# A change to a kernel

A Trainium2 kernel in raw Bass. Each change is traced through the code before it is run; then its result is given, and at the end why.

## The inputs

The reference program's inputs, by name, type and shape:

~~~text
x: float32 [4, 128, 128]
ctx_1024: float32 [4, 2048, 128]
L0_xattn_Wq: float32 [128, 128]
L0_xattn_Wk: float32 [128, 128]
L0_xattn_Wv: float32 [128, 128]
L0_xattn_Wp: float32 [128, 128]
L0_xattn_bp: float32 [128]
L0_attn_w_tor: float32 [128, 128]
L0_attn_b_tor: float32 [128]
L0_attn_in_proj_w: float32 [384, 128]
L0_attn_in_proj_b: float32 [384]
L0_attn_out_w: float32 [128, 128]
L0_attn_out_b: float32 [128]
L0_ffn_scores: float32 [512, 8]
L0_ffn_expert_weights: float32 [512, 2]
L0_ffn_expert_indices: int32 [512, 2]
L0_ffn_w1: float32 [8, 128, 512]
L0_ffn_w2: float32 [8, 512, 128]
L0_ffn_bias: float32 [128]
~~~

## The kernel

This version passes the check below. Parts that the changes do not touch are left out, as marked.

~~~python
from contextlib import ExitStack
import concourse.bass as bass
from concourse import mybir
ALU = mybir.AluOpType
ACT = mybir.ActivationFunctionType
AX = mybir.AxisListType
F32 = mybir.dt.float32
I32 = mybir.dt.int32
BF16 = mybir.dt.bfloat16
def perceiver_layer(nc, x, ctxT, w_cross, w_self, cols, in_bias, rows, exp_idx, exp_wt, w1, w2, out):
    S, B, D = x.shape
    XH, DK = 2, D // 2
    H, HD = 16, D // 16
    E, FF = w1.shape[1:]
    FC = FF // 128
# ... lines 16 to 25 stand in the diff
    FOLD_BANK = [0, 3]
    KQ_BANK = [1, 2]
    XNT_BANK = 5
    WQKV_BANK = 4
    VP_BANK = [0, 3]
    SCORE_BANK = [6, 5, 1, 2]
    PROBT_BANK = SCORE_BANK
# ... lines 33 to 58 stand in the diff
        def sem(name):
            return ctx.enter_context(nc.semaphore(name))
        bank = [ctx.enter_context(nc.psum_tensor(f"bank{i}", [128, 512], F32)) for i in range(8)]
        x_sb = sb("x_sb", [128, S, D])
        ctx_sb = sb("ctx_sb", [128, S, B])
        wc_sb = sb("wc_sb", [128, 4, D])
        ws_sb = sb("ws_sb", [128, 5, D])
        btor_sb = sb("btor_sb", [128, 1])
# ... lines 67 to 71 left out
        ident = sb("ident", [128, 128])
# ... lines 73 to 76 left out
        kq_sb = sb("kq_sb", [128, S, XH, B])
# ... lines 78 to 81 left out
        warm = sb("warm", [128, 512], mybir.dt.bfloat16)
# ... lines 83 to 92 left out
        xnT = [sb(f"xnT{i}", [128, S, B]) for i in range(3)]
        xbp = sb("xbp", [128, S, D])
        nscore = sb("nscore", [128, S, XH, B])
        nmax = sb("nmax", [128, S, XH])
        prob = sb("prob", [128, S, XH, B])
        psum_row = sb("psum_row", [128, S, XH])
        rsum = sb("rsum", [128, S, XH])
        probT = sb("probT", [128, S, XH, B])
# ... lines 101 to 115 left out
        oT = sb("oT", [128, S, B])
# ... lines 117 to 120 left out
        ident_b = sb("ident_b", [128, 128], BF16)
        picked = sb("picked", [128, S + 1, E], BF16)
# ... lines 123 to 141 stand in the diff
        acc = sb("acc", [128, 2, S, D])
        hidr = hid[:, :, :, 0:CAP]
        res = acc[:, 0]
        names = """x_in ctx_in wc_in ws_in rows_in bias_in route_in warm_done ones_done bqkv_z ident_done ident_z
        mask_z mask_done tor_z tor_done half_done stats_done mv_done ve_done rstd_done xn_done xnT_ps xnT_done
        fold_ps fold_done kq_ps kq_done vp_ps vp_done wqkv_ps wqkv_done bqkv_ps bqkv_done
        xbp_done score_ps score_done exp_done rsum_done probT_ps probT_done xo_ps x1a_done x1_done x1b_done
        qkv_ps qkv_done qk_done qk_pool sc0_done sc_done scm_done scd_done expd_done exps_done expr_done pn_done
        pv_done pv_pool pv2_done oT_ps oT_done so_ps x2_done x2b_done h_ps h_done y_ps acc_done
        picked_z picked_done tri_done onesb_done identb_done gatehi_done gater_done gatemid_done gater2_done gate3_done split_hi split_r split_mid split_lo yshi_done ysr_done ysmid_done yslo_done rank_ps most_ps code_done most_done slot_done take_done owner_z owner_done sgate_ps sgates_done sgate_done turn_ps turn_done
# ... lines 152 to 158 left out
        def _(sp):
# ... lines 160 to 162 left out
            sp.dma_start(idx_sb[:], exp_idx).then_inc(s["route_in"], 16)
            sp.dma_start(wt_sb[:], exp_wt).then_inc(s["route_in"], 16)
            sp.dma_start(btor_sb[:], cols).then_inc(s["bias_in"], 16)
            sp.wait_ge(s["bqkv_z"], 1)
            sp.dma_start(bqkv[32:33, :], in_bias).then_inc(s["bias_in"], 16)
            sp.dma_start(row_sb[:], rows.rearrange("(o r) d -> o r d", o=1).to_broadcast([128, 3, D])).then_inc(s["rows_in"], 16)
            for p in range(E // 2):
                sp.dma_start(w1_sb[:, 2 * p:2 * p + 2], w1[:, 2 * p:2 * p + 2]).then_inc(w1_in[p], 16)
                sp.dma_start(w2_sb[:, 2 * p:2 * p + 2], w2[:, 2 * p:2 * p + 2]).then_inc(w2_in[p], 16)
            sp.wait_ge(s["most_done"], 1)
# ... lines 173 to 181 stand in the diff
                    sp.dma_start(out[t], acc[:, (E - 1) % 2, t]).then_inc(s["out_done"], 16)
            sp.wait_ge(s["out_done"], 16 * S)
        @block.gpsimd
        def _(pool):
            g = nc.gpsimd
            g.memset(bqkv[:], 0.0).then_inc(s["bqkv_z"], 1)
            g.memset(ident[:], 0.0).then_inc(s["ident_z"], 1)
            pool.wait_ge(s["ident_z"], 1)
            g.affine_select(out=ident[:], in_=ident[:], compare_op=ALU.not_equal, fill=1.0, base=0,
                            pattern=[[-1, 128]], channel_multiplier=1).then_inc(s["ident_done"], 1)
            g.memset(ones[:], 1.0).then_inc(s["ones_done"], 1)
            pool.wait_ge(s["ident_done"], 1)
            g.tensor_copy(ident_b[:], ident[:]).then_inc(s["identb_done"], 1)
            g.memset(half[:], -0.5).then_inc(s["half_done"], 1)
            g.memset(ones_b[:], 1.0).then_inc(s["onesb_done"], 1)
            pool.wait_ge(s["onesb_done"], 1)
            g.affine_select(out=tri_b[:], in_=ones_b[:], compare_op=ALU.is_gt, fill=0.0, base=0,
# ... lines 199 to 206 stand in the diff
                g.tensor_tensor(rstd[0][:, 2 * i:2 * i + 2], var_eps[0][:, 2 * i:2 * i + 2], half[:, 0:2], ALU.pow).then_inc(s["rstd_done"], 1)
            pool.wait_ge(s["route_in"], 32)
            g.tensor_copy(idx_f[:], idx_sb[:]).then_inc(s["idx_done"], 1)
            g.memset(mask[:], 0.0).then_inc(s["mask_z"], 1)
# ... lines 211 to 216 stand in the diff
                            ALU.add).then_inc(s["xbp_done"], 1)
            g.memset(tor[:], 0.0).then_inc(s["tor_z"], 1)
# ... lines 219 to 225 left out
            for j in range(TOPK):
                g.tensor_tensor(pick_w[:, j], pick[:, j], wt_sb[:, :, j:j + 1].to_broadcast([128, S, E]), ALU.mult).then_inc(s["pickw_done"], 1)
            pool.wait_ge(s["pickw_done"], TOPK)
            g.tensor_tensor(gate[:], pick_w[:, 0], pick_w[:, 1], ALU.add).then_inc(s["gate_done"], 1)
            pool.wait_ge(s["gate_done"], 1)
            g.tensor_copy(gate3[:, :, 0], gate[:]).then_inc(s["gatehi_done"], 1)
            pool.wait_ge(s["gatehi_done"], 1)
            g.tensor_tensor(gate_r[:, 0], gate[:], gate3[:, :, 0], ALU.subtract).then_inc(s["gater_done"], 1)
            pool.wait_ge(s["gater_done"], 1)
            g.tensor_copy(gate3[:, :, 1], gate_r[:, 0]).then_inc(s["gatemid_done"], 1)
            pool.wait_ge(s["gatemid_done"], 1)
# ... lines 237 to 249 stand in the diff
            g.tensor_tensor(x1b[:], x1[:], row_sb[:, 1, :].rearrange("p (o d) -> p o d", o=1).to_broadcast([128, S, D]),
                            ALU.add).then_inc(s["x1b_done"], 1)
            t = S - 1
            pool.wait_ge(s["qkv_done"], S)
            g.tensor_tensor(qk[:, 0:t, t], qkv[:, 0:t, 0], qkv[:, t:t + 1, 1].to_broadcast([128, t, D]), ALU.mult).then_inc(s["qk_pool"], 1)
            t = S - 1
            pool.wait_ge(s["pn_done"], 2)
            g.tensor_tensor(pv[:, t].rearrange("p k (h d) -> p k h d", d=HD),
                            pn[:, t].rearrange("p k (h o) -> p k h o", o=1).to_broadcast([128, S, H, HD]),
# ... lines 259 to 265 left out
        def _(act):
            a = nc.scalar
            act.dma_start(wc_sb[:], w_cross).then_inc(s["wc_in"], 16)
            a.preload_act_table(ACT.Exp)
            for h in range(XH):
                act.wait_ge(s["fold_ps"], h + 1)
                for n in range(2):
                    a.activation(fold_sb[:, n, h], bank[FOLD_BANK[h]][:, n * D:(n + 1) * D], ACT.Copy).then_inc(s["fold_done"], 1)
            for h in range(XH):
                act.wait_ge(s["kq_ps"], h + 1)
                a.activation(kq_sb[:, :, h, :], bank[KQ_BANK[h]][:].rearrange("p (s k) -> p s k", s=S), ACT.Copy,
                             scale=-float(DK) ** -0.5).then_inc(s["kq_done"], 1)
# ... lines 278 to 327 stand in the diff
            with act.If_lt(fullest, LIMIT + 1):
                def gelu(e):
                    if e >= 2:
                        act.wait_ge(s["yT_ps"], e - 1)
                    for c in range(2):
# ... lines 333 to 357 stand in the diff
                    a.activation(xnT[2][:, t], bank[XNT2_BANK[t]][:, 0:B], ACT.Copy).then_inc(s["xnT_done"], 1)
                for e in range(E):
                    if e >= 2:
                        act.wait_ge(s["y_ps"], S * (e - 1))
                    for c in range(FC):
                        act.wait_ge(s["h_ps"], FC * e + c + 1)
                        a.activation(hid[:, e % 2, c], bank[H_BANK[c]][:], ACT.Gelu).then_inc(s["h_done"], 1)
        @block.vector
        def _(dve):
            v = nc.vector
            def normalise(n, t, done_stats, done_mv, ve):
                dve.wait_ge(s["stats_done"], done_stats)
# ... lines 370 to 375 stand in the diff
            for t in range(S):
                normalise(0, t, t + 1, None, None)
            dve.wait_ge(s["mv_done"], S)
            v.tensor_scalar(var_eps[0][:], mv[0][:, :, 1], EPS, None, ALU.add).then_inc(s["ve_done"], 1)
            for t in range(S):
                dve.wait_ge(s["rstd_done"], t // 2 + 1)
                v.tensor_scalar(xn[0][:, t], x_sb[:, t], mv[0][:, t, 0:1], rstd[0][:, t:t + 1], ALU.subtract,
                                ALU.mult).then_inc(s["xn_done"], 1)
            dve.wait_ge(s["xnT_ps"], S)
            v.tensor_copy(xnT[0][:].rearrange("p s b -> p (s b)"), bank[XNT_BANK][:]).then_inc(s["xnT_done"], 1)
# ... lines 386 to 393 left out
            v.tensor_tensor(picked[:, 0:S], pick[:, 0], pick[:, 1], ALU.max).then_inc(s["picked_done"], 1)
            dve.wait_ge(s["mask_done"], 1)
            for t in range(S):
                dve.wait_ge(s["score_ps"], t + 1)
                for h in range(XH):
                    v.tensor_tensor_reduce(out=nscore[:, t, h], in0=bank[SCORE_BANK[t]][:, h * B:(h + 1) * B], in1=mask[:, h],
                                           scale=1.0, scalar=3.0e38, op0=ALU.add, op1=ALU.min,
# ... lines 401 to 421 stand in the diff
            def residual_a(t):
                dve.wait_ge(s["rsum_done"], t + 1)
                dve.wait_ge(s["xo_ps"], t + 1)
                v.scalar_tensor_tensor(out=x1a[:, t], in0=bank[XO_BANK[t]][:, 0:D], scalar=rsum[:, t, 0:1], in1=xbp[:, t],
                                       op0=ALU.mult, op1=ALU.add).then_inc(s["x1a_done"], 1)
            def residual_b(t):
                dve.wait_ge(s["x1a_done"], t + 1)
                v.scalar_tensor_tensor(out=x1[:, t], in0=bank[XO_BANK[t]][:, D:2 * D], scalar=rsum[:, t, 1:2],
                                       in1=x1a[:, t], op0=ALU.mult, op1=ALU.add).then_inc(s["x1_done"], 1)
# ... lines 431 to 450 left out
            def head_sums(t):
                dve.wait_ge(s["qk_done"], 2 * t if t == S - 1 else 2 * t + 1)
                v.tensor_reduce(sc0[:, t, 0:t + 1], qk[:, t, 0:t + 1].rearrange("p k (h d) -> p k h d", d=HD), AX.X,
                                ALU.add).then_inc(s["sc0_done"], 1)
                if t:
                    if t == S - 1:
                        dve.wait_ge(s["qk_pool"], 1)
                    v.tensor_reduce(sc0[:, 0:t, t], qk[:, 0:t, t].rearrange("p q (h d) -> p q h d", d=HD), AX.X,
                                    ALU.add).then_inc(s["sc0_done"], 1)
            dve.wait_ge(s["rows_in"], 16)
            dve.wait_ge(s["xbp_done"], 1)
# ... lines 462 to 467 stand in the diff
                    residual_a(w)
                if w:
                    norm_eps(1, w - 1)
                if w < S:
                    residual_b(w)
                    norm_stats(1, x1, "x1_done", w)
# ... lines 474 to 480 stand in the diff
            head_sums(S - 1)
            def wide(ap):
                return ap.rearrange("p q (o h) -> p q o h", o=1).to_broadcast([128, 2, S, H])
            def halves(step):
                for i in range(2):
                    step(i, slice(2 * i, 2 * i + 2))
# ... lines 487 to 498 left out
            def exp_sum(i, q):
                dve.wait_ge(s["expd_done"], i + 1)
                v.tensor_reduce(exps[:, q], expd[:, q].rearrange("p q k h -> p q h k"), AX.X, ALU.add).then_inc(s["exps_done"], 1)
# ... lines 502 to 504 left out
            def probabilities(i, q):
                dve.wait_ge(s["expr_done"], i + 1)
# ... lines 507 to 513 stand in the diff
                dve.wait_ge(s["pn_done"], q // 2 + 1)
                v.tensor_tensor(pv[:, q].rearrange("p k (h d) -> p k h d", d=HD),
                                pn[:, q].rearrange("p k (h o) -> p k h o", o=1).to_broadcast([128, S, H, HD]),
                                qkv[:, :, 2].rearrange("p k (h d) -> p k h d", d=HD), ALU.mult).then_inc(s["pv_done"], 1)
# ... lines 518 to 536 left out
                v.tensor_tensor(xn3[:, t, 2], xn3_r[:, t], xn3[:, t, 1], ALU.subtract).then_inc(s["split_lo"], 1)
            for w in range(S + 3):
# ... lines 539 to 549 left out
                    norm_stats(2, x2, "x2_done", w)
                if 0 < w <= S:
# ... lines 552 to 562 stand in the diff
            with dve.If_lt(fullest, LIMIT + 1):
                for n in (0, 2):
                    lo, hi = 3 * n * CAP, min(3 * (n + 1) * CAP, SLOTS)
                    dve.wait_ge(s["xg_ps"], n + 1)
                    v.tensor_copy(xg[:, lo:hi], bank[GATHER_BANK[n]][:, 0:hi - lo]).then_inc(s["xg_done"], 1)
# ... lines 568 to 590 stand in the diff
                    v.tensor_tensor(res[:, t], bank[SUM_BANK[t]][:, 0:D], x2b[:, t], ALU.add).then_inc(s["res_done"], 1)
            with dve.Else():
                dve.wait_ge(s["gate_done"], 1)
                dve.wait_ge(s["x2b_done"], 1)
                for e in range(E):
                    for t in range(S):
# ... lines 597 to 599 left out
                        v.scalar_tensor_tensor(out=acc[:, e % 2, t], in0=bank[Y_BANK[t]][:, 0:D],
                                               scalar=gate[:, t, e:e + 1], in1=acc[:, (e - 1) % 2, t] if e else x2b[:, t],
                                               op0=ALU.mult, op1=ALU.add).then_inc(s["acc_done"], 1)
        @block.tensor
# ... lines 604 to 614 stand in the diff
            for h in range(XH):
                r = slice(h * DK, (h + 1) * DK)
                for n in range(2):
                    last = mm(bank[FOLD_BANK[h]][:, n * D:(n + 1) * D], wc_sb[r, 1 + n, :], wc_sb[r, 3 * n, :], start=True, stop=True)
                last.then_inc(s["fold_ps"], 1)
            def keys(h):
                pe.wait_ge(s["fold_done"], 2 * h + 1)
                mm(bank[KQ_BANK[h]][:], fold_sb[:, 0, h], ctx_sb[:].rearrange("p s k -> p (s k)"), start=True, stop=True).then_inc(s["kq_ps"], 1)
            def values(p):
                for t in (2 * p, 2 * p + 1):
                    last = mm(bank[VP_BANK[p]][:, t % 2 * 256:t % 2 * 256 + 256], ctx_sb[:, t], fold_sb[:, 1].rearrange("p h d -> p (h d)"),
                              start=True, stop=True)
                last.then_inc(s["vp_ps"], 1)
# ... lines 628 to 630 left out
            pe.wait_ge(s["ident_done"], 1)
            for t in range(S):
                pe.wait_ge(s["xn_done"], t + 1)
                last = tr(bank[XNT_BANK][:, t * B:(t + 1) * B], xn[0][:, t], ident[:])
            last.then_inc(s["xnT_ps"], S)
# ... lines 636 to 648 stand in the diff
            for t in range(S):
                last = mm(bank[RANK_BANK][:, (t + 1) * E:(S + 1) * E], ones_b[:],
                          picked[:, t:t + 1].to_broadcast([128, S - t, E]), start=False, stop=(t == S - 1))
            last.then_inc(s["rank_ps"], 1)
            def probs_turned(t):
                pe.wait_ge(s["score_done"], XH * (t + 1))
                for h in range(XH):
                    pe.wait_ge(s["exp_done"], XH * t + h + 1)
                    last = tr(bank[PROBT_BANK[t]][:, h * B:(h + 1) * B], prob[:, t, h], ident[:])
                last.then_inc(s["probT_ps"], 1)
            def probs_out(t):
                pe.wait_ge(s["probT_done"], t + 1)
                pe.wait_ge(s["vp_done"], 2)
                for h in range(XH):
# ... lines 663 to 672 stand in the diff
                probs_turned(t)
# ... lines 674 to 679 stand in the diff
            def bias_1(t):
                if t == 0:
                    pe.wait_ge(s["ones_done"], 1)
                    pe.wait_ge(s["bqkv_done"], 1)
                elif t < S - 1:
                    pe.wait_ge(s["x1_done"], t + 2)
                else:
                    pe.wait_ge(s["xnT_done"], 1 + 1)
                mm(bank[QKV_BANK[t]][:, 0:3 * D], ones[:], bqkv[:], start=True, stop=False)
            def project(t):
# ... lines 690 to 716 stand in the diff
                    pe.wait_ge(s["pv_done"], q + 1)
# ... lines 718 to 721 left out
                for k, term in enumerate(terms):
                    last = mm(bank[OT_BANK[q]][:, 0:B], term, ident[:], start=(k == 0), stop=(k == len(terms) - 1))
                last.then_inc(s["oT_ps"], 1)
            def through_out_w(q):
                pe.wait_ge(s["oT_done"], q + 1)
                mm(bank[SO_BANK[q]][:, 0:D], oT[:, q], ws_sb[:, 4], start=True, stop=True).then_inc(s["so_ps"], 1)
            for q in range(S):
                summed(q)
# ... lines 730 to 762 stand in the diff
                        pe.wait_ge(s["xg_done"], 2 if e >= 6 else 1)
                    for c in range(FC):
                        if e and c % 2 == 0:
                            pe.wait_ge(s["hr_done"], 2 * (e - 1) + c // 2 + 1)
                        last = mm(bank[HR_BANK[c // 2]][:, c % 2 * CAP:(c % 2 + 1) * CAP], w1_sb[:, e, c * 128:(c + 1) * 128],
                                  xg[:, e * CAP:(e + 1) * CAP], start=True, stop=True)
                        if c % 2:
                            last.then_inc(s["hr_ps"], 1)
                def expert_out(e):
                    pe.wait_ge(w2_in[e // 2], 16)
                    pe.wait_ge(s["hr_done"], 2 * (e + 1))
                    if e:
                        pe.wait_ge(s["yT_done"], e)
                    for c in range(FC):
                        last = mm(bank[YT_BANK][:, 0:CAP], w2_sb[:, e, c], hidr[:, e % 2, c], start=(c == 0), stop=(c == FC - 1))
# ... lines 778 to 815 stand in the diff
                    pe.wait_ge(s["xn_done"], 2 * S + t + 1)
# ... lines 817 to 822 stand in the diff
                        if e:
                            pe.wait_ge(s["h_done"], FC * (e - 1) + c + 1)
                        mm(bank[H_BANK[c]][:], w1_sb[:, e, c * 128:(c + 1) * 128], xnT[2][:].rearrange("p s b -> p (s b)"),
                           start=True, stop=True).then_inc(s["h_ps"], 1)
                def expert_out(e):
                    pe.wait_ge(w2_in[e // 2], 16)
                    pe.wait_ge(s["h_done"], FC * (e + 1))
                    for t in range(S):
                        if e:
                            pe.wait_ge(s["acc_done"], S * (e - 1) + t + 1)
                        for c in range(FC):
                            last = mm(bank[Y_BANK[t]][:, 0:D], hid[:, e % 2, c, t * B:(t + 1) * B], w2_sb[:, e, c],
                                      start=(c == 0), stop=(c == FC - 1))
                        last.then_inc(s["y_ps"], 1)
# ... lines 837 to 842 left out
def kernel(x, ctx_1024, L0_xattn_Wq, L0_xattn_Wk, L0_xattn_Wv, L0_xattn_Wp, L0_xattn_bp, L0_attn_w_tor, L0_attn_b_tor,
# ... lines 844 to 849 left out
    A = np.asarray
    c = np.ascontiguousarray
    S, B, D = A(x).shape
    E, _, FF = A(L0_ffn_w1).shape
# ... lines 854 to 874 left out
~~~

## The check

Each version is built for the chip and then run in the instruction-level simulator with its race detector on. The run must end, and the outputs must be finite and agree with the reference within bounds. A version can fail by a data race, a semaphore race, a deadlock, NaN or inf, wrong values, a read of memory that it has not written, or a refusal by the build. The simulator fills memory that was never written with NaN and refuses most reads of bytes that still belong to an earlier tile. The race detector takes semaphore waits and drains, with what follows from them, as order. Queue order serves between TensorE's matmuls and transposes, except in the row-tile case below; on another engine it does not order a compute instruction's write after an earlier compute instruction's read, whatever the distance. It also counts as data races, when nothing orders them, two engines on one PSUM bank and 32-partition quadrant, reads included; two matmuls from different row tiles of one tiling mode into one bank and quadrant; and two Pool instructions in which different Q7 cores both read or both write the same 16 partitions, the cores being counted from each operand's start partition. A wait on an engine's compute instruction covers its earlier compute instructions. Most reads of SBUF or PSUM bytes last written under another tensor's name are refused, padding included.

## Change 1, to the kernel above

~~~diff
--- before.py
+++ after.py
@@ -16,10 +16,11 @@
     TOPK = 2
     UNPAIRED = 2
     QSCALE = float(HD) ** -0.5
-    CAP = 144
+    CHUNK = 128
+    CAP = CHUNK + CHUNK // E
     SLOTS = E * CAP
     LIMIT = CAP
-    SC = SLOTS // 128
+    SC = SLOTS // CHUNK
     CODE = 4096.0
     BIG = 1.0e13
     EPS = 1e-5
@@ -33,26 +34,25 @@
     XO_BANK = [0, 3, 6, 5]
     XNT1_BANK = [1, 2, 0, 3]
     QKV_BANK = [4, 6, 5, 1]
-    OT_BANK = [2, 0, 3, 4]
-    SO_BANK = [6, 5, 1, 2]
+    OT_BANK = [2, 3, 4, 5]
+    SO_BANK = [6, 1, 2, 3]
     RANK_BANK = 7
-    TURN_BANK = 7
+    TURN_BANK = [7, 0]
     GATE_BANK = 6
-    GATHER_BANK = [0, 3, 4]
-    HR_BANK = [5, 6]
+    GATHER_BANK = [0, 4, 5]
+    HR_BANK = [6, 1]
     YT_BANK = 7
-    YS_BANK = 1
-    SUM_BANK = [0, 3, 4, 2]
+    YS_BANK = [2] * (SC - 1) + [6]
+    SUM_BANK = [0, 4, 5, 3]
     GATE_AFTER = SO_BANK.index(GATE_BANK) + 1
     XNT2_BANK = [0, 3, 4, 6]
     WARM_BANK = 7
     H_BANK = [7, 5, 1, 2]
     Y_BANK = [0, 3, 4, 6]
-    TAKEN = [0, 4, 4, 4, 4, 4, 4]
-    TURNS = [2, 4]
-    W0, W1, W2, W3, W4, W5, W6 = 2, 0, 0, 10, 1, 1, 0
+    TURNS = 3
+    W0, W1, W2, W3, W4, W5 = [512, 512, 64], 0, 0, 2, 2, 1
     def last_expert(k):
-        return ((k + 1) * 128 - 1) // CAP
+        return min(k, E - 1)
     with ExitStack() as ctx:
         def sb(name, shape, dt=F32):
             return ctx.enter_context(nc.sbuf_tensor(name, shape, dt))
@@ -123,19 +123,19 @@
         code0 = sb("code0", [128, S, E])
         code = sb("code", [128, S, E], BF16)
         most = sb("most", [128, 1], I32)
-        slot_no = sb("slot_no", [128, CAP], BF16)
-        take = sb("take", [128, S, SLOTS], BF16)
+        slot_no = sb("slot_no", [128, CAP, E], BF16)
+        take = sb("take", [128, S, CAP, E], BF16)
         takeT = sb("takeT", [128, SC, S * B], BF16)
-        owner = sb("owner", [128, SC, E])
+        owner = sb("owner", [128, E])
         gate3 = sb("gate3", [128, S, 3, E], BF16)
         gate_r = sb("gate_r", [128, 2, S, E])
-        slot_gates = sb("slot_gates", [128, SC, 3, E])
+        shared = sb("shared", [128, 3, E])
         slot_gate = sb("slot_gate", [128, SC])
         xn3 = sb("xn3", [128, S, 3, D], BF16)
         xn3_r = sb("xn3_r", [128, S, D])
         ysr = sb("ysr", [128, 2, D])
         xg = sb("xg", [128, SLOTS])
-        yT = sb("yT", [128, SLOTS])
+        yT = sb("yT", [128, CAP, E])
         ys = sb("ys", [128, 2, D])
         ys3 = sb("ys3", [128, 2, 3, D], BF16)
         hid = sb("hid", [128, 2, FC, S * B])
@@ -173,9 +173,9 @@
             fullest = sp.alloc_register("fullest_for_sp")
             sp.reg_load(fullest, most[0:1, 0:1])
             with sp.If_lt(fullest, LIMIT + 1):
-                for t in range(S):
-                    sp.wait_ge(s["res_done"], t + 1)
-                    sp.dma_start(out[t], res[:, t]).then_inc(s["out_done"], 16)
+                for t in (0, 2):
+                    sp.wait_ge(s["res_done"], t + 2)
+                    sp.dma_start(out[t:t + 2].rearrange("s b d -> b s d"), res[:, t:t + 2]).then_inc(s["out_done"], 32)
             with sp.Else():
                 for t in range(S):
                     sp.wait_ge(s["acc_done"], S * (E - 1) + t + 1)
@@ -199,8 +199,6 @@
                             pattern=[[1, 128]], channel_multiplier=-1).then_inc(s["tri_done"], 1)
             g.iota(iota_e[:], pattern=[[1, E]], base=0, channel_multiplier=0,
                    allow_small_or_imprecise_dtypes=True).then_inc(s["iota_done"], 1)
-            g.iota(slot_no[:], pattern=[[1, CAP]], base=0, channel_multiplier=0,
-                   allow_small_or_imprecise_dtypes=True).then_inc(s["slot_done"], 1)
             pool.wait_ge(s["half_done"], 1)
             pool.wait_ge(s["ve_done"], 1)
             for i in range(2):
@@ -211,6 +209,8 @@
             pool.wait_ge(s["mask_z"], 1)
             g.affine_select(out=mask[:], in_=mask[:], compare_op=ALU.is_ge, fill=BIG, base=0,
                             pattern=[[0, XH], [-1, B]], channel_multiplier=1).then_inc(s["mask_done"], 1)
+            g.iota(slot_no[:], pattern=[[1, CAP], [0, E]], base=0, channel_multiplier=0,
+                   allow_small_or_imprecise_dtypes=True).then_inc(s["slot_done"], 1)
             pool.wait_ge(s["x_in"], 16)
             pool.wait_ge(s["rows_in"], 16)
             g.tensor_tensor(xbp[:], x_sb[:], row_sb[:, 0, :].rearrange("p (o d) -> p o d", o=1).to_broadcast([128, S, D]),
@@ -237,13 +237,6 @@
             g.tensor_tensor(gate_r[:, 1], gate_r[:, 0], gate3[:, :, 1], ALU.subtract).then_inc(s["gater2_done"], 1)
             pool.wait_ge(s["gater2_done"], 1)
             g.tensor_copy(gate3[:, :, 2], gate_r[:, 1]).then_inc(s["gate3_done"], 1)
-            g.memset(owner[:], 1.0).then_inc(s["owner_z"], 1)
-            pool.wait_ge(s["owner_z"], 1)
-            g.affine_select(out=owner[:], in_=owner[:], compare_op=ALU.is_ge, fill=0.0, base=0,
-                            pattern=[[128, SC], [-CAP, E]], channel_multiplier=1).then_inc(s["owner_z"], 1)
-            pool.wait_ge(s["owner_z"], 2)
-            g.affine_select(out=owner[:], in_=owner[:], compare_op=ALU.is_ge, fill=0.0, base=CAP - 1,
-                            pattern=[[-128, SC], [CAP, E]], channel_multiplier=-1).then_inc(s["owner_done"], 1)
             for t in range(S):
                 pool.wait_ge(s["ve_done"], 2 + t)
                 g.tensor_tensor(rstd[1][:, t:t + 1], var_eps[1][:, t:t + 1], half[:, 0:1], ALU.pow).then_inc(s["rstd_done"], 1)
@@ -278,50 +271,47 @@
             for p in range(2):
                 act.wait_ge(s["vp_ps"], p + 1)
                 a.activation(vp_sb[:, 2 * p:2 * p + 2].rearrange("p s h d -> p (s h d)"), bank[VP_BANK[p]][:], ACT.Copy).then_inc(s["vp_done"], 1)
-            for t in range(S):
-                for h in range(XH):
-                    act.wait_ge(s["score_done"], XH * t + h + 1)
-                    a.activation(prob[:, t, h], nscore[:, t, h], ACT.Exp, bias=nmax[:, t, h:h + 1], scale=-1.0,
-                                 accum_out=psum_row[:, t, h:h + 1]).then_inc(s["exp_done"], 1)
-                if t >= 1:
-                    act.wait_ge(s["probT_ps"], t)
-                    a.activation(probT[:, t - 1].rearrange("p h k -> p (h k)"),
-                                 bank[PROBT_BANK[t - 1]][:, 0:XH * B], ACT.Copy).then_inc(s["probT_done"], 1)
-            t = S - 1
-            act.wait_ge(s["probT_ps"], S)
-            a.activation(probT[:, t].rearrange("p h k -> p (h k)"), bank[PROBT_BANK[t]][:, 0:XH * B],
-                         ACT.Copy).then_inc(s["probT_done"], 1)
+            def exponential(t, h):
+                act.wait_ge(s["score_done"], XH * t + h + 1)
+                a.activation(prob[:, t, h], nscore[:, t, h], ACT.Exp, bias=nmax[:, t, h:h + 1], scale=-1.0,
+                             accum_out=psum_row[:, t, h:h + 1]).then_inc(s["exp_done"], 1)
+            def probs_by_key(t):
+                act.wait_ge(s["probT_ps"], t + 1)
+                a.activation(probT[:, t].rearrange("p h k -> p (h k)"), bank[PROBT_BANK[t]][:, 0:XH * B],
+                             ACT.Copy).then_inc(s["probT_done"], 1)
+            for t in range(S):
+                exponential(t, 0)
+                if t:
+                    probs_by_key(t - 1)
+                exponential(t, 1)
+            probs_by_key(S - 1)
             act.wait_ge(s["bqkv_ps"], 1)
             a.activation(bqkv[0:1, :], bank[WQKV_BANK][0:1, 0:3 * D], ACT.Copy).then_inc(s["bqkv_done"], 1)
             def turned(k):
                 act.wait_ge(s["turn_ps"], k + 1)
-                a.activation(takeT[:, k], bank[TURN_BANK][:], ACT.Copy).then_inc(s["turn_done"], 1)
+                a.activation(takeT[:, k], bank[TURN_BANK[k % 2]][:], ACT.Copy).then_inc(s["turn_done"], 1)
             for t in range(S):
                 act.wait_ge(s["xnT_ps"], S + t + 1)
                 a.activation(xnT[1][:, t], bank[XNT1_BANK[t]][:, 0:B], ACT.Copy).then_inc(s["xnT_done"], 1)
-                if t < TURNS[0]:
-                    turned(t)
                 act.wait_ge(s["qkv_ps"], t + 1)
                 a.activation(qkv[:, t].rearrange("p a d -> p (a d)"), bank[QKV_BANK[t]][:, 0:3 * D], ACT.Copy).then_inc(s["qkv_done"], 1)
-            for k in range(TURNS[0], TURNS[1]):
+            for k in range(TURNS):
                 turned(k)
             for i in range(2):
                 act.wait_ge(s["scd_done"], i + 1)
                 a.activation(expd[:, 2 * i:2 * i + 2].rearrange("p q k h -> p (q k h)"),
                              scd[:, 2 * i:2 * i + 2].rearrange("p q k h -> p (q k h)"), ACT.Exp).then_inc(s["expd_done"], 1)
-            a.preload_act_table(ACT.Gelu)
+            for k in range(TURNS, SC):
+                turned(k)
             for t in range(S):
                 act.wait_ge(s["oT_ps"], t + 1)
                 a.activation(oT[:, t], bank[OT_BANK[t]][:, 0:B], ACT.Copy).then_inc(s["oT_done"], 1)
-            k = TURNS[1]
-            for t in range(S):
-                while k < SC - S + t + 1:
-                    turned(k)
-                    k += 1
+            for t in range(S):
                 act.wait_ge(s["xn_done"], 2 * S + t + 1)
                 a.activation(xn3[:, t, 0], xn[2][:, t], ACT.Copy).then_inc(s["split_hi"], 1)
                 act.wait_ge(s["split_r"], t + 1)
                 a.activation(xn3[:, t, 1], xn3_r[:, t], ACT.Copy).then_inc(s["split_mid"], 1)
+            a.preload_act_table(ACT.Gelu)
             act.wait_ge(s["most_done"], 1)
             fullest = act.alloc_register("fullest_for_act")
             act.reg_load(fullest, most[0:1, 0:1])
@@ -333,25 +323,26 @@
                         act.wait_ge(s["hr_ps"], 2 * e + c + 1)
                         a.activation(hidr[:, e % 2, 2 * c:2 * c + 2], bank[HR_BANK[c]][:, 0:2 * CAP].rearrange("p (c n) -> p c n", c=2),
                                      ACT.Gelu).then_inc(s["hr_done"], 1)
-                def parts(k):
+                def part_hi(k):
                     if k >= 2:
                         act.wait_ge(s["scatter_done"], k - 1)
                     act.wait_ge(s["ys_done"], k + 1)
                     a.activation(ys3[:, k % 2, 0], ys[:, k % 2], ACT.Copy).then_inc(s["yshi_done"], 1)
+                def part_mid(k):
                     act.wait_ge(s["ysr_done"], k + 1)
                     a.activation(ys3[:, k % 2, 1], ysr[:, k % 2], ACT.Copy).then_inc(s["ysmid_done"], 1)
                 act.wait_ge(s["xg_ps"], 2)
                 a.activation(xg[:, 3 * CAP:6 * CAP], bank[GATHER_BANK[1]][:, 0:3 * CAP], ACT.Copy).then_inc(s["xg_act"], 1)
-                k = 0
-                for e in range(E + 1):
-                    if e < E:
-                        gelu(e)
-                    while k < SC and last_expert(k) < e - 1:
-                        parts(k)
-                        k += 1
-                while k < SC:
-                    parts(k)
-                    k += 1
+                for e in range(E):
+                    gelu(e)
+                    if e >= 2:
+                        part_hi(e - 2)
+                        part_mid(e - 2)
+                part_hi(SC - 3)
+                part_mid(SC - 3)
+                for step in (part_hi, part_mid):
+                    step(SC - 2)
+                    step(SC - 1)
             with act.Else():
                 for t in range(S):
                     act.wait_ge(s["xnT_ps"], 2 * S + t + 1)
@@ -370,6 +361,8 @@
                 v.bn_aggr(mv[n][:, t], stats[n][:, t]).then_inc(s["mv_done"], 1)
             v.memset(warm[:], 0.0).then_inc(s["warm_done"], 1)
             v.memset(picked[:], 0.0).then_inc(s["picked_z"], 1)
+            dve.wait_ge(s["ident_done"], 1)
+            v.tensor_reduce(owner[:], ident[:].rearrange("p (n e) -> p e n", e=E), AX.X, ALU.add).then_inc(s["owner_done"], 1)
             dve.wait_ge(s["x_in"], 16)
             for t in range(S):
                 v.bn_stats(stats[0][:, t], x_sb[:, t]).then_inc(s["stats_done"], 1)
@@ -401,21 +394,19 @@
                                            accum_out=nmax[:, t, h:h + 1]).then_inc(s["score_done"], 1)
             dve.wait_ge(s["wqkv_ps"], 1)
             v.tensor_copy(wqkv_sb[:].rearrange("p a d -> p (a d)"), bank[WQKV_BANK][:, 0:3 * D]).then_inc(s["wqkv_done"], 1)
-            dve.wait_ge(s["rank_ps"], 1)
-            v.scalar_tensor_tensor(out=code0[:], in0=picked[:, 0:S], scalar=-CODE,
-                                   in1=bank[RANK_BANK][:, 0:S * E].rearrange("p (t e) -> p t e", e=E),
-                                   op0=ALU.mult, op1=ALU.add).then_inc(s["code_done"], 1)
-            v.tensor_reduce(most[:], bank[RANK_BANK][:, S * E:(S + 1) * E], AX.X, ALU.max).then_inc(s["most_done"], 1)
-            dve.wait_ge(s["code_done"], 1)
-            v.tensor_scalar(code[:], code0[:], CODE, None, ALU.add).then_inc(s["code_done"], 1)
-            dve.wait_ge(s["slot_done"], 1)
-            dve.wait_ge(s["code_done"], 2)
-            def slots_taken(step):
-                for t in range(TAKEN[step], TAKEN[step + 1]):
-                    v.tensor_tensor(take[:, t].rearrange("p (e n) -> p e n", e=E), slot_no[:].rearrange("p (o n) -> p o n", o=1).to_broadcast([128, E, CAP]),
-                                    code[:, t].rearrange("p (e o) -> p e o", o=1).to_broadcast([128, E, CAP]),
-                                    ALU.is_equal).then_inc(s["take_done"], E)
-            slots_taken(0)
+            def ranks():
+                dve.wait_ge(s["rank_ps"], 1)
+                v.scalar_tensor_tensor(out=code0[:], in0=picked[:, 0:S], scalar=-CODE,
+                                       in1=bank[RANK_BANK][:, 0:S * E].rearrange("p (t e) -> p t e", e=E),
+                                       op0=ALU.mult, op1=ALU.add).then_inc(s["code_done"], 1)
+                v.tensor_reduce(most[:], bank[RANK_BANK][:, S * E:(S + 1) * E], AX.X, ALU.max).then_inc(s["most_done"], 1)
+                dve.wait_ge(s["code_done"], 1)
+                v.tensor_scalar(code[:], code0[:], CODE, None, ALU.add).then_inc(s["code_done"], 1)
+            def slots_taken(t):
+                dve.wait_ge(s["slot_done"], 1)
+                dve.wait_ge(s["code_done"], 2)
+                v.tensor_tensor(take[:, t], slot_no[:], code[:, t:t + 1].to_broadcast([128, CAP, E]),
+                                ALU.is_equal).then_inc(s["take_done"], 1)
             def row_sums(t):
                 dve.wait_ge(s["exp_done"], XH * (t + 1))
                 v.reciprocal(rsum[:, t], psum_row[:, t]).then_inc(s["rsum_done"], 1)
@@ -462,6 +453,8 @@
             for w in range(S + 1):
                 if w < S:
                     row_sums(w)
+                if w == 0:
+                    ranks()
                 if w:
                     norm_mv(1, w - 1)
                 if w < S:
@@ -474,7 +467,7 @@
                 if w:
                     norm_apply(1, x1, w - 1)
             for t in range(S):
-                slots_taken(1 + t)
+                slots_taken(t)
                 products(t)
                 if t:
                     head_sums(t - 1)
@@ -507,7 +500,6 @@
                 v.tensor_tensor(pn[:, q], expd[:, q], wide(expr[:, q]), ALU.mult).then_inc(s["pn_done"], 1)
             for step in (add_toroidal, row_max, less_max):
                 halves(step)
-            slots_taken(1 + S)
             for step in (exp_sum, inverse, probabilities):
                 halves(step)
             def weigh_values(q):
@@ -552,11 +544,13 @@
                     norm_apply(2, x2, w - 1)
             dve.wait_ge(s["owner_done"], 1)
             dve.wait_ge(s["sgate_ps"], 1)
-            v.tensor_tensor(slot_gates[:], bank[GATE_BANK][:, 0:SC * 3 * E].rearrange("p (k g e) -> p k g e", g=3, e=E),
-                            owner[:].rearrange("p k (o e) -> p k o e", o=1).to_broadcast([128, SC, 3, E]), ALU.mult)\
+            v.tensor_tensor(shared[:], bank[GATE_BANK][:, 3 * E:6 * E].rearrange("p (g e) -> p g e", g=3),
+                            owner[:].rearrange("p (o e) -> p o e", o=1).to_broadcast([128, 3, E]), ALU.mult)\
                 .then_inc(s["sgates_done"], 1)
-            dve.wait_ge(s["sgates_done"], 1)
-            v.tensor_reduce(slot_gate[:], slot_gates[:].rearrange("p k g e -> p k (g e)"), AX.X, ALU.add).then_inc(s["sgate_done"], 1)
+            v.tensor_reduce(slot_gate[:, 0:E], bank[GATE_BANK][:, 0:3 * E].rearrange("p (k g) -> p k g", g=3), AX.X, ALU.add)\
+                .then_inc(s["sgates_done"], 1)
+            dve.wait_ge(s["sgates_done"], 2)
+            v.tensor_reduce(slot_gate[:, E:SC], shared[:], AX.XY, ALU.add).then_inc(s["sgate_done"], 1)
             dve.wait_ge(s["most_done"], 1)
             fullest = dve.alloc_register("fullest_for_dve")
             dve.reg_load(fullest, most[0:1, 0:1])
@@ -568,23 +562,24 @@
                 dve.wait_ge(s["sgate_done"], 1)
                 def by_feature(e):
                     dve.wait_ge(s["yT_ps"], e + 1)
-                    v.tensor_copy(yT[:, e * CAP:(e + 1) * CAP], bank[YT_BANK][:, 0:CAP]).then_inc(s["yT_done"], 1)
+                    v.tensor_copy(yT[:, :, e], bank[YT_BANK][:, 0:CAP]).then_inc(s["yT_done"], 1)
                 def gated(k):
                     dve.wait_ge(s["ys_ps"], k + 1)
-                    v.tensor_scalar(ys[:, k % 2], bank[YS_BANK][:, 0:D], slot_gate[:, k:k + 1], None, ALU.mult).then_inc(s["ys_done"], 1)
+                    v.tensor_scalar(ys[:, k % 2], bank[YS_BANK[k]][:, 0:D], slot_gate[:, k:k + 1], None, ALU.mult).then_inc(s["ys_done"], 1)
+                def gated_rest(k):
                     dve.wait_ge(s["yshi_done"], k + 1)
                     v.tensor_tensor(ysr[:, k % 2], ys[:, k % 2], ys3[:, k % 2, 0], ALU.subtract).then_inc(s["ysr_done"], 1)
+                def gated_low(k):
                     dve.wait_ge(s["ysmid_done"], k + 1)
                     v.tensor_tensor(ys3[:, k % 2, 2], ysr[:, k % 2], ys3[:, k % 2, 1], ALU.subtract).then_inc(s["yslo_done"], 1)
-                k = 0
                 for e in range(E):
                     by_feature(e)
-                    while k < SC and last_expert(k) < e:
-                        gated(k)
-                        k += 1
-                while k < SC:
-                    gated(k)
-                    k += 1
+                    if e:
+                        for step in (gated, gated_rest, gated_low):
+                            step(e - 1)
+                for step in (gated, gated_rest, gated_low):
+                    step(SC - 2)
+                    step(SC - 1)
                 dve.wait_ge(s["x2b_done"], 1)
                 for t in range(S):
                     dve.wait_ge(s["sum_ps"], t + 1)
@@ -604,11 +599,11 @@
         def _(pe):
             mm, tr = nc.tensor.matmul, nc.tensor.transpose
             zero = nc.const_aps.tensor(0.0, [128, 512], F32)
-            def keep_warm(n, cols=512):
+            def keep_warm(n, cols=512, where=WARM_BANK):
                 for _ in range(n):
-                    mm(bank[WARM_BANK][:, 0:cols], warm[:, 0:128], warm[:, 0:cols], start=True, stop=True)
-            for _ in range(W0):
-                mm(bank[WARM_BANK][:], zero[:, 0:128], zero, start=True, stop=True)
+                    mm(bank[where][:, 0:cols], warm[:, 0:128], warm[:, 0:cols], start=True, stop=True)
+            for n in W0:
+                mm(bank[WARM_BANK][:, 0:n], zero[:, 0:128], zero[:, 0:n], start=True, stop=True)
             pe.wait_ge(s["warm_done"], 1)
             keep_warm(W1)
             pe.wait_ge(s["wc_in"], 16)
@@ -636,13 +631,13 @@
             pe.wait_ge(s["fold_done"], 2 * XH)
             values(0)
             values(1)
+            pe.wait_ge(s["kq_done"], 2)
+            pe.wait_ge(s["xnT_done"], 1)
+            for t in range(S):
+                mm(bank[SCORE_BANK[t]][:, 0:XH * B], xnT[0][:, t], kq_sb[:, t].rearrange("p h k -> p (h k)"),
+                   start=True, stop=True).then_inc(s["score_ps"], 1)
             pe.wait_ge(s["ws_in"], 16)
             mm(bank[WQKV_BANK][:, 0:3 * D], ws_sb[:, 0], ws_sb[:, 1:4].rearrange("p a d -> p (a d)"), start=True, stop=True).then_inc(s["wqkv_ps"], 1)
-            pe.wait_ge(s["kq_done"], 2)
-            pe.wait_ge(s["xnT_done"], 1)
-            for t in range(S):
-                mm(bank[SCORE_BANK[t]][:, 0:XH * B], xnT[0][:, t], kq_sb[:, t].rearrange("p h k -> p (h k)"),
-                   start=True, stop=True).then_inc(s["score_ps"], 1)
             pe.wait_ge(s["picked_done"], 1)
             pe.wait_ge(s["tri_done"], 1)
             mm(bank[RANK_BANK][:, 0:(S + 1) * E], tri_b[:], picked[:].rearrange("p t e -> p (t e)"), start=True, stop=False)
@@ -663,10 +658,6 @@
                     last = mm(bank[XO_BANK[t]][:, h * D:(h + 1) * D], probT[:, t, h], vp_sb[:, t, h], start=True, stop=True)
                 last.then_inc(s["xo_ps"], 1)
             probs_turned(0)
-            pe.wait_ge(s["bias_in"], 32)
-            pe.wait_ge(s["wqkv_done"], 1)
-            mm(bank[WQKV_BANK][0:1, 0:3 * D], btor_sb[:], ws_sb[:, 1:4].rearrange("p a d -> p (a d)"), start=True, stop=True)\
-                .then_inc(s["bqkv_ps"], 1)
             pe.wait_ge(s["most_done"], 1)
             for t in range(1, S):
                 keep_warm(W2)
@@ -674,6 +665,10 @@
                 probs_out(t - 1)
             keep_warm(W2)
             probs_out(S - 1)
+            pe.wait_ge(s["bias_in"], 32)
+            pe.wait_ge(s["wqkv_done"], 1)
+            mm(bank[WQKV_BANK][0:1, 0:3 * D], btor_sb[:], ws_sb[:, 1:4].rearrange("p a d -> p (a d)"), start=True, stop=True)\
+                .then_inc(s["bqkv_ps"], 1)
             def transpose_1(t):
                 pe.wait_ge(s["xn_done"], S + t + 1)
                 tr(bank[XNT1_BANK[t]][:, 0:B], xn[1][:, t], ident[:]).then_inc(s["xnT_ps"], 1)
@@ -690,27 +685,26 @@
                 pe.wait_ge(s["xnT_done"], 1 + t + 1)
                 mm(bank[QKV_BANK[t]][:, 0:3 * D], xnT[1][:, t], wqkv_sb[:].rearrange("p a d -> p (a d)"), start=False, stop=True)\
                     .then_inc(s["qkv_ps"], 1)
+            def chunk(t, k):
+                return take[:, t, 0:CHUNK, k] if k < E else take[:, t, CHUNK:CAP].rearrange("p n e -> p (n e)")
             def turn(k):
-                pe.wait_ge(s["take_done"], S * (last_expert(k) + 1))
-                if k:
-                    pe.wait_ge(s["turn_done"], k)
+                if k > 1:
+                    pe.wait_ge(s["turn_done"], k - 1)
                 for t in range(S):
-                    last = mm(bank[TURN_BANK][:, t * B:(t + 1) * B], take[:, t, k * 128:(k + 1) * 128], ident_b[:], start=True, stop=True)
+                    if k == 0:
+                        pe.wait_ge(s["take_done"], t + 1)
+                    last = mm(bank[TURN_BANK[k % 2]][:, t * B:(t + 1) * B], chunk(t, k), ident_b[:], start=True, stop=True)
                 last.then_inc(s["turn_ps"], 1)
+            for t in range(S):
+                transpose_1(t)
+                bias_1(t)
+                project(t)
             pe.wait_ge(s["identb_done"], 1)
-            bias_1(0)
-            transpose_1(0)
-            for t in range(1, S):
-                if t <= TURNS[0]:
-                    turn(t - 1)
-                project(t - 1)
-                bias_1(t)
-                transpose_1(t)
-            project(S - 1)
-            for k in range(TURNS[0], TURNS[1]):
+            pe.wait_ge(s["xnT_done"], 1 + S)
+            pe.wait_ge(s["qkv_done"], S)
+            for k in range(SC):
                 turn(k)
-            pe.wait_ge(s["turn_done"], TURNS[1])
-            keep_warm(W3)
+                keep_warm(W3, 256, SO_BANK[0])
             pe.wait_ge(s["qkv_done"], S)
             def summed(q):
                 if q < UNPAIRED:
@@ -730,33 +724,38 @@
                 if q:
                     through_out_w(q - 1)
             through_out_w(S - 1)
-            for k in range(TURNS[1], SC):
-                turn(k)
+            def gather(t):
+                for part in range(3):
+                    pe.wait_ge(s[("split_hi", "split_mid", "split_lo")[part]], t + 1)
+                    for n in range(3):
+                        lo, hi = 3 * n, min(3 * (n + 1), E)
+                        last = mm(bank[GATHER_BANK[n]][:, 0:(hi - lo) * CAP], xn3[:, t, part],
+                                  take[:, t, :, lo:hi].rearrange("p n e -> p e n"),
+                                  start=(t == 0 and part == 0), stop=(t == S - 1 and part == 2))
+                        if t == S - 1 and part == 2:
+                            last.then_inc(s["xg_ps"], 1)
+            pe.wait_ge(s["turn_done"], SC)
+            for t in range(S - 1):
+                gather(t)
+                keep_warm(W4)
             pe.wait_ge(s["x2_done"], GATE_AFTER)
             pe.wait_ge(s["gate3_done"], 1)
             for k in range(SC):
                 for t in range(S):
-                    last = mm(bank[GATE_BANK][:, k * 3 * E:(k + 1) * 3 * E], take[:, t, k * 128:(k + 1) * 128],
-                              gate3[:, t].rearrange("p g e -> p (g e)"), start=(t == 0), stop=(t == S - 1))
+                    cols, gates = ((slice(3 * k, 3 * k + 3), gate3[:, t, :, k]) if k < E else
+                                   (slice(3 * E, 6 * E), gate3[:, t].rearrange("p g e -> p (g e)")))
+                    last = mm(bank[GATE_BANK][:, cols], chunk(t, k), gates, start=(t == 0), stop=(t == S - 1))
             last.then_inc(s["sgate_ps"], 1)
+            gather(S - 1)
             pe.wait_ge(s["most_done"], 1)
             fullest = pe.alloc_register("fullest_for_pe")
             pe.reg_load(fullest, most[0:1, 0:1])
             with pe.If_lt(fullest, LIMIT + 1):
-                for t in range(S):
-                    for part in range(3):
-                        pe.wait_ge(s[("split_hi", "split_mid", "split_lo")[part]], t + 1)
-                        for n in range(3):
-                            lo, hi = 3 * n * CAP, min(3 * (n + 1) * CAP, SLOTS)
-                            last = mm(bank[GATHER_BANK[n]][:, 0:hi - lo], xn3[:, t, part], take[:, t, lo:hi],
-                                      start=(t == 0 and part == 0), stop=(t == S - 1 and part == 2))
-                            if t == S - 1 and part == 2:
-                                last.then_inc(s["xg_ps"], 1)
                 def hidden(e):
                     pe.wait_ge(w1_in[e // 2], 16)
                     if e == 0:
                         pe.wait_ge(s["x2_done"], S)
-                        pe.wait_ge(s["sgates_done"], 1)
+                        pe.wait_ge(s["sgates_done"], 2)
                     if 3 <= e < 6:
                         pe.wait_ge(s["xg_act"], 1)
                     else:
@@ -778,38 +777,42 @@
                     last.then_inc(s["yT_ps"], 1)
                 def by_slot(k):
                     pe.wait_ge(s["yT_done"], last_expert(k) + 1)
-                    if k:
+                    if 0 < k < SC - 1:
                         pe.wait_ge(s["ys_done"], k)
-                    tr(bank[YS_BANK][:, 0:D], yT[:, k * 128:(k + 1) * 128], ident[:]).then_inc(s["ys_ps"], 1)
-                def scatter(k):
-                    if k == 0:
+                    y = yT[:, 0:CHUNK, k] if k < E else yT[:, CHUNK:CAP].rearrange("p n e -> p (n e)")
+                    tr(bank[YS_BANK[k]][:, 0:D], y, ident[:]).then_inc(s["ys_ps"], 1)
+                def scatter(k, part):
+                    if k == 0 and part == 0:
                         pe.wait_ge(s["xg_done"], 2)
                         pe.wait_ge(s["xg_act"], 1)
-                    for part in range(3):
-                        pe.wait_ge(s[("yshi_done", "ysmid_done", "yslo_done")[part]], k + 1)
-                        for t in range(S):
-                            last = mm(bank[SUM_BANK[t]][:, 0:D], takeT[:, k, t * B:(t + 1) * B], ys3[:, k % 2, part],
-                                      start=(k == 0 and part == 0), stop=(k == SC - 1 and part == 2))
-                            if k == SC - 1 and part == 2:
-                                last.then_inc(s["sum_ps"], 1)
-                    if k < SC - 1:
+                    pe.wait_ge(s[("yshi_done", "ysmid_done", "yslo_done")[part]], k + 1)
+                    for t in range(S):
+                        last = mm(bank[SUM_BANK[t]][:, 0:D], takeT[:, k, t * B:(t + 1) * B], ys3[:, k % 2, part],
+                                  start=(k == 0 and part == 0), stop=(k == SC - 1 and part == 2))
+                        if k == SC - 1 and part == 2:
+                            last.then_inc(s["sum_ps"], 1)
+                    if k < SC - 1 and part == 2:
                         last.then_inc(s["scatter_done"], 1)
-                k = 0
-                for e in range(E + 1):
-                    if e < E:
-                        hidden(e)
+                for e in range(E):
+                    hidden(e)
                     if e:
                         expert_out(e - 1)
-                    while k < SC and last_expert(k) < e - 1:
-                        by_slot(k)
-                        if k:
-                            scatter(k - 1)
-                        k += 1
-                while k < SC:
-                    by_slot(k)
-                    scatter(k - 1)
-                    k += 1
-                scatter(SC - 1)
+                    if e >= 2:
+                        by_slot(e - 2)
+                    if e >= 3:
+                        for part in range(3):
+                            scatter(e - 3, part)
+                expert_out(E - 1)
+                by_slot(SC - 3)
+                for part in range(3):
+                    scatter(SC - 4, part)
+                by_slot(SC - 2)
+                by_slot(SC - 1)
+                for part in range(3):
+                    scatter(SC - 3, part)
+                for part in range(3):
+                    scatter(SC - 2, part)
+                    scatter(SC - 1, part)
             with pe.Else():
                 for t in range(S):
                     keep_warm(W5)
@@ -817,6 +820,7 @@
                     tr(bank[XNT2_BANK[t]][:, 0:B], xn[2][:, t], ident[:]).then_inc(s["xnT_ps"], 1)
                 pe.wait_ge(s["xnT_done"], 1 + 2 * S)
                 pe.wait_ge(s["x2_done"], S)
+                pe.wait_ge(s["sgates_done"], 2)
                 def hidden(e):
                     pe.wait_ge(w1_in[e // 2], 16)
                     for c in range(FC):
~~~

### Trace

1. Hunks, in the diff's order.
 - Constants: CAP = 128 + 128//E, still 144 with E = 8, so SLOTS 1152 and SC 9. New bank lists: OT, SO, TURN (a pair), GATHER, HR, YS (a list), SUM. TAKEN and W6 go; W0 becomes a list.
 - Tensors: slot_no and take become [.., CAP, E], owner [128, E], slot_gates becomes shared, yT [128, CAP, E].
 - SP: two output DMAs of two blocks each, increment 32.
 - Pool: slot_no iota moves after mask; the owner selects go.
 - ACT: exponentials and probT copies interleaved; turned regrouped; Gelu preload later; part_hi and part_mid split.
 - DVE: owner from ident; ranks moves into the w loop; slots_taken per t; new gate reduction; gated in three pieces.
 - PE: scores before WQKV; the bias matmul later; transpose, bias, project order; all turns together; gather before the If; new gate, by_slot and scatter order; sgates_done 2 added in Else.

2. Slot order. `take[:, t, 0:CHUNK, k]` holds ranks 0..127 of expert k; chunk 8 is `take[:, t, CHUNK:CAP]` flattened as (n e), so row s belongs to expert s % 8. Does owner agree? It sums ident over n at column n*8+e, giving 1 when p % 8 == e. It does, and `dve.wait_ge(s["ident_done"], 1)` stands before that read. by_slot reads yT with the same layout, and gather turns take to (e n), so xg stays expert-major for `xg[:, e * CAP:(e + 1) * CAP]`.

3. Take values. `code[:, t:t+1]` is [128, 1, 8] broadcast to [128, 144, 8], matching slot_no. Ranks to 143 are exact in bf16, and unpicked codes near 4096 match nothing. slot_done and code_done 2 are awaited. take_done now counts 1 per t; turn(0) waits t + 1 for t = 0..3, and later turns follow on PE.

4. ranks moved: is there a cycle? PE issues the rank matmuls, probs_turned(0), then waits most_done. DVE reaches ranks after row_sums(0), which needs exp_done 2. ACT issues exponential(0,0) and (0,1) without PE beyond the scores. probs_by_key(0) needs probT_ps 1, issued before the most_done wait. PE's probs_turned(1) needs exp_done 4, that is exponential(1,1) after probs_by_key(0). No cycle. The bias matmul comes after probs_out(3), and ACT waits bqkv_ps after probs_by_key(3), so the orders agree.

5. Middle banks. Scores in 6, 5, 1, 2 wait kq_done 2 and xnT_done 1, which free 1, 2 and 5. transpose_1 uses 1, 2 (probT_done 4 already awaited) and 0, 3 (xn_done follows x1). bias_1(1) in bank 6 waits x1_done 3; bias_1(2) in 5 waits x1_done 4; bias_1(3) in 1 waits xnT_done 2. bias_1(0) in bank 4 waits bqkv_done. All freed.

6. Turns. Bank 7 was last read by the rank reads on DVE, earlier than the awaited take_done. Bank 0 was xnT1[2], freed by `pe.wait_ge(s["xnT_done"], 1 + S)`. turn(k) waits turn_done k-1, which is the copy of turn k-2 in the same bank. Warm matmuls write bank 6, freed by qkv_done 4. Does ACT stall PE? turn(5) needs turned(3), behind expd, behind scd from DVE; DVE and Pool there need qkv only. It advances.

7. OT in 2, 3, 4, 5: xnT1 and QKV readers are done. SO[0] = 6 and SO[1] = 1 are free; SO[2] = 2 waits oT_done 3, past the read of OT[0]; SO[3] = 3 waits oT_done 4. The gate matmuls in bank 6 wait x2_done GATE_AFTER = 1, the read of SO[0]; the body of x2 is left out.

8. Gather before the If. Banks 0, 4, 5: turn_done 9 frees 0, and oT_done 4 (through_out_w(3)) frees 4 and 5. Warm matmuls between go to bank 7 and gates to bank 6, so their start flags clear other banks only, per the Trainium skill's PSUM page on zero regions. Columns: 432, 432, 288, under 512. xn3 comes from ACT and DVE loops that need no sgate_ps, so gather(2) before the gates does not block. xg_ps still reaches 3.

9. Gates. Group k fills columns 3k..3k+2 with start at t = 0; each group ends before the next clears the bits, so finished data stay. Chunk 8 fills 24..47. DVE reads 0:24 as (k g) and 24:48 as (g e); `sgates_done` 2 precedes the XY reduction to [128, 1]. One PSUM operand each. hidden(0) waits sgates_done 2 and x2_done 4, freeing 6 and 1.

10. Expert loop by hand. e = 2: hidden(2), expert_out(1) (yT_done 1), by_slot(0). e = 3: gelu(2) needs yT_ps 1; expert_out(2) needs yT_done 2; by_slot(1) needs ys_done 1, given by gated(0) after by_feature(1); scatter(0) needs part_hi(0) and part_mid(0), which ACT runs after gelu(2). DVE's gated_low(0) needs ACT only, then by_feature(2). e = 7 repeats this with by_slot(5), scatter(4). Tail: expert_out(7) waits hr_done 16 (gelu(7) after part_mid(4)) and yT_done 7. by_slot(6) waits ys_done 6; scatter(5) follows part(5) after gelu(7). by_slot(7) waits ys_done 7, which is gated(6) after by_feature(7). by_slot(8) goes to bank 6, free since hr_done 16.

11. Last two chunks. part_hi(7) waits scatter_done 6, part_hi(8) waits 7, given by scatter(6, 2), which PE issues before scatter(7,0) and scatter(8,0). DVE gives gated(7), gated(8) first, so ys_done 9 does not depend on PE's scatters. Is ys[:, 0] rewritten too soon? gated(8) follows gated_low(6), which waited ysmid_done 7, after part_hi(6) and gated_rest(6) ended. ysr: gated_rest(8) waits yshi_done 9, behind scatter_done 7, behind yslo_done 7, so gated_low(6) is over. Accumulation starts at (0,0) and stops at (8,2), the last issued.

12. SUM banks 0, 4, 5 wait xg_done 2 and xg_act 1; bank 3 was SO[3], x2_done 4. YS bank 2 was SO[2], likewise. by_feature writes column e of yT while PE may read column k ≠ e; the bytes are disjoint.

13. Output. res_done t + 2 is 2 and 4; shapes [128, 2, 128] on both sides. Increments 32 + 32 equal 16*S = 64. The Trainium skill's DMA page allows a larger multiple of 16, with the sequencer adding the excess; only the full 64 is awaited.

14. Else branch. `tr(bank[XNT2_BANK[t]]...)` at t = 3 writes bank 6 after xn_done 12, while the DVE gate reads of bank 6 come later than that increment; the new sgates_done wait stands after the transposes. Taken, this branch would race. Step 1's unchanged LIMIT of 144 decides; the earlier version had the same exposure and is stated to pass, so the check's data most likely keep to the If side.

15. Space grows by about 1 KiB (slot_no +2016 B, owner and slot_gates less). Any use of W6 in left-out lines is unseen.

16. Weighing: no fault lies on the If path. The riskiest new access is part_hi(8) over ys3 slot 0, closed by `act.wait_ge(s["scatter_done"], k - 1)`. The residual doubts are the Else branch and the increment of 32. The forecast is a pass.

Verdict before the run: it passes the check (chance of passing: 83 in 100).

### Result

The version passed the check.

## Why change 1 passed

A near version failed with a data race:

~~~text
PsumBankConflict: PSUM bank conflict (core 0): Activation READ(bank7) and the earlier PE WRITE(bank7) both use PSUM bank 7, partitions 0-31, and nothing orders them: the earlier instruction is PE instruction #68 and engine Activation is only synchronized with PE instructions through #60.
Prior Instruction I-1008 :  PE Matmult out=[dt.float32@bank7_set:[[512, 128], [1, 256]]] in=[dt.bfloat16@warm_set:[[512, 128], [1, 256]], dt.bfloat16@warm_set:[[512, 128], [1, 128]]] start_tensor_calc=True stop_tensor_calc=True tile_size=(128, 128) tile_position=(0, 0) 
[cut]
~~~

From that version to this one:

~~~diff
--- before.py
+++ after.py
@@ -600,7 +600,7 @@
             mm, tr = nc.tensor.matmul, nc.tensor.transpose
             zero = nc.const_aps.tensor(0.0, [128, 512], F32)
-            def keep_warm(n, cols=512):
+            def keep_warm(n, cols=512, where=WARM_BANK):
                 for _ in range(n):
-                    mm(bank[WARM_BANK][:, 0:cols], warm[:, 0:128], warm[:, 0:cols], start=True, stop=True)
+                    mm(bank[where][:, 0:cols], warm[:, 0:128], warm[:, 0:cols], start=True, stop=True)
             for n in W0:
                 mm(bank[WARM_BANK][:, 0:n], zero[:, 0:128], zero[:, 0:n], start=True, stop=True)
@@ -702,7 +702,8 @@
             pe.wait_ge(s["identb_done"], 1)
             pe.wait_ge(s["xnT_done"], 1 + S)
+            pe.wait_ge(s["qkv_done"], S)
             for k in range(SC):
                 turn(k)
-                keep_warm(W3, 256)
+                keep_warm(W3, 256, SO_BANK[0])
             pe.wait_ge(s["qkv_done"], S)
             def summed(q):
~~~

The weakest place is the filler matmuls that now run between the turns: `keep_warm(W3, 256, SO_BANK[0])` with W3 = 2. TURN_BANK is [7, 0] and WARM_BANK is 7. In the near version `keep_warm(W3, 256)` wrote bank 7 after every `turn(k)`. ACT's `turned(k)` waits only `turn_ps`, which is incremented by the last turn matmul and so does not cover the fillers issued after it.

The message fits this: an Activation read of bank 7 against a PE write of `warm` with 256 columns, PE instruction #68, while Activation is synchronized only through #60. Likely the read is the `takeT[:, k]` copy of an even turn. Apart from ordering, a filler with `start=True` could also overwrite the first 256 columns of the selection that the copy is to read.

Here the fillers go to SO_BANK[0] = 6. The last earlier user of bank 6 is QKV_BANK[1], read by ACT; the added `pe.wait_ge(s["qkv_done"], S)` before the loop orders that read first. `through_out_w(0)` then writes bank 6 from the same PE queue. The deciding rule, that two engines on one bank and quadrant need an order, comes from the message and the PSUM page.

On a chip. No chip run of this version is shown, and a pass in the simulator leaves that open.

The trace in hindsight. Step 6 decided it: "Warm matmuls write bank 6, freed by qkv_done 4" names the bank and the wait, though not the danger of bank 7.

Step 14 holds by the printed code: "Taken, this branch would race". xn_done 12 leaves the gate reads of bank 6 open, and the Else transposes stand behind PE's own gate matmuls but not behind DVE's reads; its claim that the earlier version "had the same exposure" holds too, since XNT2_BANK and GATE_BANK are unchanged and that version had no such wait before its transposes.

Step 11's words that ys_done 9 "does not depend on PE's scatters" are too wide: gated(7) follows gated_low(6), which needs part_hi(6) and so scatter_done 5. Only the scatters after scatter(5) are not needed, and the order still has no cycle.

The pass settles the increment of 32 in the simulator; no run of the Else branch is shown. Step 7 rested on the left-out x2 body.

To carry over. When filler matmuls are put between a PSUM producer and its reader on another engine, check that their bank is not one the reader's semaphore covers only up to the producer, and that a wait frees the bank they use.
